# A change to a kernel

A Trainium2 kernel in raw Bass. Each change is traced through the code before it is run; then its result is given, and at the end why.

## The inputs

From the reference program:

~~~python
kernel_name = 'mk_prb_d1_jaxref_r8_dc11f1'
_drawn_inputs = setup_inputs
def setup_inputs(seed: int=0):
    np.random.seed(seed)
    _w = jnp.asarray
    def _L0_attn_setup():
        import jax, jax.numpy as jnp
        import numpy as np
        D_MODEL = 128
        SCALE = float(np.sqrt(D_MODEL))
        key = jax.random.key(seed)
        k1, k2, k3 = jax.random.split(key, 3)
        input_data = jax.random.normal(k1, (4, 256, D_MODEL), dtype=jnp.float32)
        qk = jax.random.normal(k2, (D_MODEL, D_MODEL), dtype=jnp.float32) / SCALE
        ov = jax.random.normal(k3, (D_MODEL, D_MODEL), dtype=jnp.float32) / SCALE
        return {'input_data': input_data, 'qk': qk, 'ov': ov}
    _L0_attn_in = _L0_attn_setup()
    def _L0_ffn_setup():
        import jax, jax.numpy as jnp
        import numpy as np
        B, S, D, F, E = (8, 128, 128, 512, 8)
        EPS = 1e-05
        key = jax.random.key(seed)
        ks = jax.random.split(key, 4)
        s = 0.02
        return {'input_features': jax.random.normal(ks[0], (B, S, D), jnp.float32), 'centroids': jax.random.normal(ks[1], (E, D), jnp.float32) * 0.1, 'ln_g': jnp.ones((E, D), jnp.float32), 'ln_b': jnp.zeros((E, D), jnp.float32), 'w1': jax.random.normal(ks[2], (E, D, F), jnp.float32) * s, 'b1': jnp.zeros((E, F), jnp.float32), 'w2': jax.random.normal(ks[3], (E, F, D), jnp.float32) * s, 'b2': jnp.zeros((E, D), jnp.float32)}
    _L0_ffn_in = _L0_ffn_setup()
    _d = {'L0_attn_input_data': _L0_attn_in['input_data'], 'L0_attn_qk': _L0_attn_in['qk'], 'L0_attn_ov': _L0_attn_in['ov'], 'L0_ffn_centroids': _L0_ffn_in['centroids'], 'L0_ffn_ln_g': _L0_ffn_in['ln_g'], 'L0_ffn_ln_b': _L0_ffn_in['ln_b'], 'L0_ffn_w1': _L0_ffn_in['w1'], 'L0_ffn_b1': _L0_ffn_in['b1'], 'L0_ffn_w2': _L0_ffn_in['w2'], 'L0_ffn_b2': _L0_ffn_in['b2']}
    _x0 = _d['L0_attn_input_data']
    _d['L0_attn_input_data'] = jax.random.normal(jax.random.fold_in(jax.random.key(seed), 1), (2, 2048, 128), dtype=_x0.dtype)
    del _x0
    return _d
def setup_inputs(seed=0):
    import zlib
    import numpy as np
    out = dict(_drawn_inputs(seed))
    spreads = {'L0_ffn_ln_g': (1.0, 0.6),
     'L0_ffn_ln_b': (0.0, 2.0),
     'L0_ffn_b1': (0.0, 0.635),
     'L0_ffn_b2': (0.0, 0.1)}
    factors = {}
    for name, (base, spread) in spreads.items():
        noise = np.random.default_rng([zlib.crc32(name.encode()), seed]).standard_normal(out[name].shape)
        drawn = base * np.exp(spread * noise) if base else spread * noise
        out[name] = jnp.asarray(drawn.astype(out[name].dtype))
    for name, factor in factors.items():
        out[name] = (out[name] * factor).astype(out[name].dtype)
    return out
~~~

## The kernel

This version passes the check below. Parts that the changes do not touch are left out, as marked.

~~~python
import concourse.bass as bass
from concourse import mybir
from contextlib import ExitStack
F32 = mybir.dt.float32
F16 = mybir.dt.float16
BF16 = mybir.dt.bfloat16
I32 = mybir.dt.int32
U8 = mybir.dt.uint8
U32 = mybir.dt.uint32
ALU = mybir.AluOpType
ACT = mybir.ActivationFunctionType
AX = mybir.AxisListType
P = 128
EPS = 1e-5
W_SCALE = 16.0
QK_SCALE = 64.0
# ... lines 17 to 20 left out
GT = 4
BG = 4
STEP0 = [0, 4, 12, 24]
STEPS = 40
# ... lines 25 to 28 left out
def maxima(b, g):
    return [("M", b, g, i, c) for c in range(g + 1) for i in range(GT)]
def spread(jobs, first, last, slots):
    n = last - first + 1
    for k, job in enumerate(jobs):
# ... lines 34 to 60 stand in the diff
        slots[27 + g].append(("V", 4 + g))
    slots[30].append(("BLK",))
    slots[32].append(("SIG",))
    order = pre
    for n in range(STEPS):
# ... lines 66 to 72 left out
BANKED = ("T", "Q", "V", "W1", "M", "SH", "AFF", "CNT")
def halves_of_first(order):
    done, open_e = [], None
    for job in order:
# ... lines 77 to 90 left out
    for k, job in enumerate(work):
# ... lines 92 to 94 left out
    slots = [[] for _ in range(STEPS)]
# ... lines 96 to 108 left out
def build(nc, x, qk, ov, cent, ln_g, ln_b, w1, b1, w2, b2, sorted_x, sorted_y, out):
    B, S, D = x.shape
    E, _, F = w1.shape
    assert D == P and B == 2 and S == BG * GT * P and E & (E - 1) == 0
    N = B * S
    NT = N // P
    GW = GT * P
    NG = N // GW
    BT = S // P
    FC = F // P
    FT = 2
    NS = NT + E - 1
    NP = (NS + FT - 1) // FT
# ... lines 122 to 132 stand in the diff
    x_t = x.rearrange("b (t p) d -> p (b t) d", p=P)
    out_t = out.rearrange("b (t p) d -> p (b t) d", p=P)
    with ExitStack() as ctx:
        def sb(name, shape, dt=F32):
            return ctx.enter_context(nc.sbuf_tensor(name, shape, dt))
        def sem(name):
            return ctx.enter_context(nc.semaphore(name))
        x_sb = sb("x_sb", [P, NT, P])
        xn = sb("xn", [P, NT, P])
        yg = xn
        kT_hi = sb("kT_hi", [P, N], F16)
# ... lines 144 to 165 stand in the diff
        ov_sb = sb("ov_sb", [P, P])
        ov_hi = sb("ov_hi", [P, P], F16)
        ov_lo = sb("ov_lo", [P, P], F16)
        U_sb = sb("U_sb", [P, P])
        G_hi = sb("G_hi", [P, P], F16)
        G_lo = sb("G_lo", [P, P], F16)
        A_e = sb("A_e", [P, E, P])
        ident = sb("ident", [P, P])
        ident16 = sb("ident16", [P, P], F16)
        minus16 = sb("minus16", [P, P], F16)
        CT = sb("CT", [P, P])
        onesf = sb("onesf", [P, P])
        ones16 = sb("ones16", [P, P], F16)
        upper = sb("upper", [P, P], F16)
        mask_qk = sb("mask_qk", [P, P], BF16)
        mask_kq = sb("mask_kq", [P, P], BF16)
# ... lines 182 to 188 stand in the diff
        nt = sb("nt", [P, NT])
        col0 = sb("col0", [P, NT])
        amax = sb("amax", [P, NT])
        eneg = sb("eneg", [P, NT])
        alpha = sb("alpha", [P, NT])
# ... lines 194 to 200 left out
        base = sb("base", [P, E])
# ... lines 202 to 207 left out
        tile_e = sb("tile_e", [1, NS + 4], I32)
        zero = sb("zero", [P, 2 * P], F16)
# ... lines 210 to 212 left out
        p_sb = sb("p_sb", [P, R, GW])
        p_hi = sb("p_hi", [P, R, GW], F16)
        p_lo = sb("p_lo", [P, R, GW], F16)
        inv_den = sb("inv_den", [P, GT])
        xs_sb = sb("xs_sb", [P, 2, FT, P])
        xs_n = sb("xs_n", [P, 2, FT, P])
        x2T = sb("x2T", [P, 2, 2, FT, P], F16)
        h_hi = sb("h_hi", [P, HB, FC * P], F16)
        h_lo = sb("h_lo", [P, HB, FC * P], F16)
        y_sb = sb("y_sb", [P, 2, FT * P])
        psum = ctx.enter_context(nc.psum_tensor("psum", [P, 8, 512], F32))
        bank = [psum[:, i, :] for i in range(8)]
# ... lines 225 to 231 stand in the diff
        s_zero = sem("s_zero")
        s_zeroed = sem("s_zeroed")
        s_c1p = sem("s_c1p")
        s_c1 = sem("s_c1")
        s_ovhi = sem("s_ovhi")
        s_ov = sem("s_ov")
        s_c2p = sem("s_c2p")
# ... lines 239 to 253 stand in the diff
        s_r2c = sem("s_r2c")
        s_r2 = sem("s_r2")
# ... lines 256 to 260 left out
        s_klo = sem("s_klo")
        s_qp = sem("s_qp")
        s_qhi = sem("s_qhi")
        s_qlo = sem("s_qlo")
# ... lines 265 to 270 stand in the diff
        s_w1lo = sem("s_w1lo")
        s_w2s = sem("s_w2s")
# ... lines 273 to 288 left out
        s_max = sem("s_max")
# ... lines 290 to 292 left out
        s_shift = sem("s_shift")
        s_sc = sem("s_sc")
        s_exp = sem("s_exp")
        s_plo = sem("s_plo")
        s_pv = sem("s_pv")
# ... lines 298 to 312 left out
        s_out = sem("s_out")
        SCORE = (0, 1, 2)
# ... lines 315 to 327 stand in the diff
                last_in_beside = dict(last_in)
        ALL = FIRST + BESIDE_FLAT + LAST
        nth = {kind: {job: k for k, job in enumerate(j for j in ALL if j[0] == kind)}
               for kind in ("T", "Q", "V", "W1", "M", "SH", "AFF", "W2", "BASE")}
        lns = [job[1:] for job in FIRST if job[0] == "ROW"]
        def freed(job):
# ... lines 334 to 340 stand in the diff
        def sums(b, g):
            return (5, 6) if b and g % 2 == 0 else (3, 4)
        sorted_rows = sorted_x.bitcast(F32)
        w1_bytes, w2_bytes, pick_bytes = (flat(t[:]).bitcast(U8) for t in (w1_hl, w2_hl, pick))
        def expert_tiles(of_bytes, e, n):
            return [of_bytes[:, bass.ds(e * (n * 2 * P) + c * 2 * P, 2 * P)].bitcast(F16) for c in range(n)]
        def tile(t, i):
# ... lines 348 to 353 stand in the diff
        def turned_at(m):
            return (m + 5) // 2 if m % 2 and m + 5 < 2 * NP else None
# ... lines 356 to 362 left out
        def _(sp):
            for g in range(NG):
                sp.dma_start(x_sb[:, g * GT:(g + 1) * GT, :], x_t[:, g * GT:(g + 1) * GT, :]).then_inc(s_xin[g], 16)
            for dst, src in ((b1_sb[0:E, :], b1), (b1_sb[E:2 * E, :], b1),
# ... lines 367 to 387 stand in the diff
            src = sorted_rows.rearrange("(k t p) d -> k p t d", p=P, t=FT)
            dst = sorted_y.rearrange("(k t p) d -> k p t d", p=P, t=FT)
            def load_sorted(k, u):
                sp.dma_start(xs_sb[:, u, :, :], src[k, :, :, :]).then_inc(s_xs[u], 16)
            def store_sorted(k, u):
                sp.wait_ge(s_ysb, k + 1)
# ... lines 394 to 402 left out
            for g in range(NG):
                sp.wait_ge(s_sum, g + 1)
                if g == NG - 1:
                    sp.wait_ge(s_att, NG)
                sp.dma_start(out_t[:, g * GT:(g + 1) * GT, :], x_sb[:, g * GT:(g + 1) * GT, :]).then_inc(s_out, 16)
            sp.wait_ge(s_out, 16 * NG)
# ... lines 409 to 460 stand in the diff
                          allow_small_or_imprecise_dtypes=True).then_inc(s_const, 1)
                pool.affine_select(out=upper[:], in_=onesf[:], compare_op=ALU.is_gt, fill=0.0, base=0,
                                   pattern=row, channel_multiplier=-1).then_inc(s_const, 1)
                pool.affine_select(out=ones16[:], in_=onesf[:], compare_op=ALU.is_ge, fill=0.0, base=0,
                                   pattern=row, channel_multiplier=0).then_inc(s_const, 1)
                pool.affine_select(out=ahead[:], in_=onesf[:, 0:E * E].rearrange("p (a b) -> p a b", b=E),
                                   compare_op=ALU.is_gt, fill=0.0, base=0, pattern=[[1, E], [-1, E]],
                                   channel_multiplier=0).then_inc(s_const, 1)
            def base_of(g):
                on = slice(g * GT, (g + 1) * GT)
                pool.wait_ge(*normalised(g))
                pool.tensor_tensor(out=x_sb[:, on, 1:P], in0=x_sb[:, on, 1:P], in1=xn[:, on, 1:P],
                                   op=ALU.add).then_inc(s_base, 1)
# ... lines 474 to 481 stand in the diff
                    e = job[1]
                    pool.wait_ge(s_w2hi, e + 1)
                    pool.tensor_tensor(out=w2_hl[:, e, F:2 * F], in0=w2_raw[:, e % RW, :], in1=w2_hl[:, e, 0:F],
                                       op=ALU.subtract).then_inc(s_w2lo, 1)
                if job[0] == "BASE":
                    base_of(job[1])
                if job[0] == "COL0":
                    pool.wait_ge(s_rs, len(lns))
# ... lines 490 to 508 left out
            for k in range(NP):
# ... lines 510 to 512 left out
                scale = xs_sb[:, u, :, 0:1].broadcast_to([P, FT, P - 1])
# ... lines 514 to 521 left out
            for i in range(NT):
                pool.indirect_dma_start(out=yg[:, i, :], out_offset=None, in_=sorted_y[0:NS * P, :],
                                        in_offset=bass.IndirectOffsetOnAxis(
# ... lines 525 to 531 stand in the diff
                        v.bn_stats(stats[:, t, :], x_sb[:, t, :]).then_inc(s_bn, 1)
                v.wait_ge(s_bn, g1 * GT)
# ... lines 534 to 561 stand in the diff
                                              ALU.subtract, ALU.mult)
# ... lines 563 to 581 stand in the diff
                aff = bank[bank_of["AFF", h]][:, 0:BT * E].rearrange("p (t e) -> p t e", e=E)
                n = 4 * h
                v.wait_ge(s_affp, h + 1)
                v.tensor_reduce(amax[:, on], aff, AX.X, ALU.max).then_inc(s_choose, 1)
                v.wait_ge(s_choose, n + 1)
                v.tensor_tensor(hit[:, on, :], aff, amax[:, on].unsqueeze(2).broadcast_to(wide),
                                ALU.is_equal).then_inc(s_aff, 1)
# ... lines 589 to 678 left out
            def work(job):
# ... lines 680 to 684 left out
                if kind == "C1":
                    v.wait_ge(s_ovhi, 1)
                    v.scalar_tensor_tensor(out=ov_lo[:], in0=bank[2][:, 0:P], scalar=QK_SCALE, in1=ov_hi[:],
                                           op0=ALU.mult, op1=ALU.subtract).then_inc(s_ov, 1)
                if kind == "C2":
                    v.wait_ge(s_ghi, 2)
                    v.scalar_tensor_tensor(out=G_lo[:], in0=bank[3][:, 0:P], scalar=QK_SCALE, in1=G_hi[:],
                                           op0=ALU.mult, op1=ALU.subtract).then_inc(s_fold, 1)
                    v.scalar_tensor_tensor(out=cent_lo[:], in0=bank[4][:, 0:E], scalar=QK_SCALE, in1=cent_hi[:],
# ... lines 694 to 704 stand in the diff
                    v.tensor_tensor(cols(kT_lo, g), bank[bank_of[job]][:], cols(kT_hi, g), ALU.subtract).then_inc(s_klo, 1)
                if kind == "Q":
                    g = job[1]
                    v.wait_ge(s_qhi, nth["Q"][job] + 1)
                    v.scalar_tensor_tensor(out=cols(qT_lo, g), in0=bank[bank_of[job]][:], scalar=1.0 / QK_SCALE,
# ... lines 710 to 722 stand in the diff
                if kind == "AFF":
                    choose_experts(job[1])
                if kind == "R2":
                    second_variances()
                if kind == "ROW2":
# ... lines 728 to 736 left out
            def turned(k, u):
                v.wait_ge(s_x2Thi, k + 1)
                hi, lo = (x2T[:, u, half, :, :].rearrange("p t d -> p (t d)") for half in range(2))
                v.tensor_tensor(lo, bank[TURN][:, 0:FT * P], hi, ALU.subtract).then_inc(s_x2T, 1)
            def lows(k):
                v.wait_ge(s_hhi, k + 1)
# ... lines 743 to 749 stand in the diff
                work(job)
            for k in range(2):
# ... lines 752 to 766 left out
        def _(a):
            for dst, src in ((small[0:8, :], cent), (small[8:16, :], ln_g), (small[16:24, :], ln_b),
                             (qk_sb[:], qk), (ov_sb[:], ov)):
                a.dma_start(dst, src).then_inc(s_win, 16)
            def exp_step(n):
# ... lines 772 to 790 stand in the diff
                        ins = a.activation(xn[:, t, 1:P], x_sb[:, t, 1:P], ACT.Identity, bias=mr[:, t:t + 1],
                                           scale=r1[:, t:t + 1])
                        if t % GT == GT - 1:
# ... lines 794 to 801 stand in the diff
                    a.activation(G_hi[:], bank[3][:, 0:P], ACT.Copy, scale=QK_SCALE).then_inc(s_ghi, 1)
# ... lines 803 to 814 stand in the diff
                    a.activation(cols(kT_hi, g), bank[bank_of[job]][:], ACT.Copy).then_inc(s_khi, 1)
                if kind == "Q":
# ... lines 817 to 826 stand in the diff
                    a.wait_ge(s_w1p, e + 1)
                    a.activation(w1_hl[:, e, 0:F], bank[bank_of[job]][:], ACT.Copy, scale=1.0 / W_SCALE).then_inc(s_w1hi, 1)
                if kind == "W1b":
                    e = job[1]
                    a.wait_ge(s_w1s, e + 1)
                    a.activation(w1_hl[:, e, F:2 * F], bank[bank_of["W1", e]][:], ACT.Copy, scale=1.0 / W_SCALE).then_inc(s_w1lo, 1)
# ... lines 833 to 882 left out
        def _(pe):
# ... lines 884 to 915 left out
            def affinities(job):
# ... lines 917 to 919 left out
                for t in range(BT):
                    hi, lo = (k[:, (h * BT + t) * P:(h * BT + t + 1) * P] for k in (kT_hi, kT_lo))
                    to = at[:, t * E:(t + 1) * E]
# ... lines 923 to 926 left out
            def counts(job):
                at = free_bank(job)
                pe.wait_ge(s_onehot, 2)
                mm(at[:, 0:NT * E], upper[:], flat(onehot16[:]), start=True, stop=False, skip_group_check=True)
                for t in range(NT):
                    to = at[:, (t + 1) * E:(NT + 1) * E].rearrange("p (t e) -> p t e", e=E)
                    m = mm(to, ones16[:], onehot16[:, t:t + 1, :].broadcast_to([P, NT - t, E]), start=False,
# ... lines 934 to 949 stand in the diff
            def max_unit(job):
                _, b, g, i, c = job
                at = free_bank(job)
                diag = c == g
                w = (i + 1) * P if diag else GW
                q = (b * BG + g) * GW + i * P
                k = b * S + c * GW
                pe.wait_ge(s_qhi, nth["Q"]["Q", b * BG + g] + 1)
# ... lines 958 to 961 left out
            def shift(job):
                k = job[1] * BG + job[2]
                at = free_bank(job)
# ... lines 965 to 968 left out
            def scores(n):
# ... lines 970 to 982 left out
                if diag:
                    m = mm(at[:, off:off + P], ident16[:], mask_kq[:], start=False, stop=True)
                m.then_inc(s_sc, 1)
            def weighted(n):
                b, g, j = step_of(n)
# ... lines 988 to 1011 stand in the diff
                    mm(bank[2][:, 0:P], CT[:], ov_sb[:], start=True, stop=True).then_inc(s_c1p, 1)
                if kind == "C2":
                    pe.wait_ge(s_c1, 2)
                    mm(bank[4][:, 0:E], CT[:], smallT[:, 0:E], start=True, stop=True)
                    mm(bank[3][:, 0:P], U_sb[:], CT[:], start=True, stop=True).then_inc(s_c2p, 1)
                    pe.wait_ge(s_const, N_EARLY)
# ... lines 1018 to 1060 left out
            def output(k, e):
# ... lines 1062 to 1071 left out
                for c in range(FC):
                    hi, lo = w[c], w[FC + c]
                    at = slice(c * P, (c + 1) * P)
# ... lines 1075 to 1084 left out
            stage = [0]
            for job in FIRST:
                work(job)
            pe.wait_ge(s_tile_e, 1)
# ... lines 1089 to 1094 stand in the diff
                turn(k, k)
            for k in range(HB):
                hidden(k, e[k])
            e += experts(HEAD, HALF - HEAD)
            pe.wait_ge(s_att, BG)
# ... lines 1100 to 1119 left out
def kernel(**inputs):
# ... lines 1121 to 1125 left out
    arrays, args = {}, []
# ... lines 1127 to 1130 left out
    B, S, D = inputs['L0_attn_input_data'].shape
    E = inputs['L0_ffn_w1'].shape[0]
# ... lines 1133 to 1139 left out
~~~

## The check

Each version is built for the chip and then run in the instruction-level simulator with its race detector on. The run must end, and the outputs must be finite and agree with the reference within bounds. A version can fail by a data race, a semaphore race, a deadlock, NaN or inf, wrong values, a read of memory that it has not written, or a refusal by the build. The simulator fills memory that was never written with NaN and refuses most reads of bytes that still belong to an earlier tile. The race detector takes semaphore waits and drains, with what follows from them, as order. Queue order serves between TensorE's matmuls and transposes, except in the row-tile case below; on another engine it does not order a compute instruction's write after an earlier compute instruction's read, whatever the distance. It also counts as data races, when nothing orders them, two engines on one PSUM bank and 32-partition quadrant, reads included; two matmuls from different row tiles of one tiling mode into one bank and quadrant; and two Pool instructions in which different Q7 cores both read or both write the same 16 partitions, the cores being counted from each operand's start partition. A wait on an engine's compute instruction covers its earlier compute instructions. Most reads of SBUF or PSUM bytes last written under another tensor's name are refused, padding included.

## Change 1, to the kernel above

~~~diff
--- before.py
+++ after.py
@@ -34,27 +34,28 @@
         slots[first + k * n // len(jobs)].append(job)
 def first_order():
     m00, m01, m02, m03 = (maxima(0, g) for g in range(BG))
-    pre = [("VAR", 0, 1), ("VAR", 1, 2), ("PICK",), ("ROW", 0, 1), ("C1",), ("VAR", 2, 4), ("ROW", 1, 2), ("C2",), ("T", 0)]
-    pre += [("T", 1), ("VAR", 4, 6), ("AE",), ("ROW", 2, 4), ("Q", 0), ("T", 2), ("VAR", 6, 8), ("ROW", 4, 6), ("V", 0)]
-    pre += [("T", 3), ("ROW", 6, 8), ("R2",), ("MISC",)] + m00
-    pre += [("Q", 1), ("BIAS",), ("SH", 0, 0), ("T", 4), ("W1", 0), ("V", 1)] + m01[:4]
-    pre += [("X", 0), ("T", 5), ("X", 1)] + m01[4:]
+    pre = [("VAR", 0, 1), ("VAR", 1, 2), ("C1",), ("ROW", 0, 1), ("C2",), ("T", 0), ("AE",), ("VAR", 2, 3), ("ROW", 1, 2)]
+    pre += [("Q", 0), ("BIAS",), ("T", 1), ("VAR", 3, 4), ("MISC",)] + m00 + [("ROW", 2, 3), ("W1", 0), ("V", 0)]
+    pre += [("SH", 0, 0), ("Q", 1), ("VAR", 4, 5), ("T", 2), ("W1", 1), ("ROW", 3, 4), ("X", 0)] + m01[:4]
+    pre += [("V", 1), ("VAR", 5, 6), ("T", 3), ("X", 1), ("W1", 2)] + m01[4:] + [("ROW", 4, 5), ("SH", 0, 1), ("VAR", 6, 7)]
+    pre += [("T", 4), ("W1", 3)]
     slots = [[] for _ in range(STEPS)]
-    slots[0] += [("AFF", 0), ("T", 6), ("W2", 0)]
-    slots[1] += [("SH", 0, 1), ("T", 7), ("W2", 1)]
-    slots[2] += [("ROW2",), ("AFF", 1), ("COL0",), ("W2", 2)]
-    slots[3] += [("Q", 2), ("CNT",), ("W2", 3)]
-    spread(m02, 4, 8, slots)
+    slots[0] += [("ROW", 5, 6), ("T", 5), ("VAR", 7, 8)]
+    slots[1] += [("ROW", 6, 7), ("AFF", 0)]
+    slots[2] += [("T", 6), ("ROW", 7, 8), ("R2",)]
+    slots[3] += [("T", 7), ("ROW2",), ("COL0",), ("W2", 0)]
+    slots[4] += [("AFF", 1), ("Q", 2)]
+    slots[5] += [("CNT",), ("V", 2)]
+    spread(m02, 5, 9, slots)
     slots[9] += [("SH", 0, 2)]
-    slots[5] += [("V", 2)]
     slots[7] += [("Q", 3)]
     spread(m03, 10, 20, slots)
     slots[21] += [("SH", 0, 3)]
     slots[11] += [("V", 3)]
+    for e in range(4, 8):
+        slots[4 * (e - 4) + 8].append(("W1", e))
     for e in range(1, 8):
-        slots[2 + 3 * e].append(("W1", e))
-    for e in range(4, 8):
-        slots[e].append(("W2", e))
+        slots[3 + e].append(("W2", e))
     for g in range(4):
         slots[4 + g].append(("BASE", g))
         slots[22 + g].append(("Q", 4 + g))
@@ -122,11 +123,12 @@
     HB = 3
     R = 3
     RW = 3
+    RW1 = 6
     SCALE = float(D) ** -0.5
     N_SMALL = 5
-    N_EARLY = 5
+    N_EARLY = 13
     BY_VECTOR = 2
-    N_CONST = N_EARLY + 13
+    N_CONST = N_EARLY + 8
     FIRST = first_order()
     BESIDE, LATE = middle_orders(NS)
     LAST = last_order(LATE)
@@ -144,22 +146,26 @@
         kT_lo = sb("kT_lo", [P, N], F16)
         qT_hi = sb("qT_hi", [P, N], F16)
         qT_lo = sb("qT_lo", [P, N], F16)
-        v_hi = sb("v_hi", [P, NT, P + 2], F16)
-        v_lo = sb("v_lo", [P, NT, P], F16)
-        w1_raw = sb("w1_raw", [P, RW, F])
+        v_full = sb("v_full", [P, BT, P + 1])
+        v_hi = sb("v_hi", [P, BT, P + 2], F16)
+        v_lo = sb("v_lo", [P, BT, P], F16)
+        w1_raw = sb("w1_raw", [P, RW1, F])
         w2_raw = sb("w2_raw", [P, RW, F])
         b1_sb = sb("b1_sb", [2 * E, F])
         b1_hi = sb("b1_hi", [2 * E, F], F16)
-        b1_hl = sb("b1_hl", [2 * E, F], F16)
+        b1_hl = sb("b1_hl", [P, F], F16)
+        lower_half = sb("lower_half", [P, 1])
+        choice = sb("choice", [P, E])
         pick = sb("pick", [P, E, P], F16)
-        pick_first = sb("pick_first", [2 * E, E, P], F16)
+        pick_first = sb("pick_first", [P, E, P], F16)
         w1_hl = sb("w1_hl", [P, E, 2 * F], F16)
         w2_hl = sb("w2_hl", [P, E, 2 * F], F16)
         b2_sb = sb("b2_sb", [2 * E, P])
         b2_hi = sb("b2_hi", [2 * E, P], F16)
         b2_hl = sb("b2_hl", [P, P], F16)
         small = sb("small", [3 * 8, P])
-        smallT = sb("smallT", [P, 3 * 8])
+        smallT = sb("smallT", [P, E])
+        gainT = sb("gainT", [P, 2 * E])
         cent_hi = sb("cent_hi", [P, E], F16)
         cent_lo = sb("cent_lo", [P, E], F16)
         qk_sb = sb("qk_sb", [P, P])
@@ -182,7 +188,8 @@
         stats = sb("stats", [P, NT, 6])
         mv = sb("mv", [P, NT, 2])
         ve = sb("ve", [P, NT])
-        sq = sb("sq", [P, NT])
+        eps = sb("eps", [P, 1])
+        logs = sb("logs", [P, NT])
         r1 = sb("r1", [P, NT])
         r2 = sb("r2", [P, NT])
         mr = sb("mr", [P, NT])
@@ -225,7 +232,7 @@
         s_xin = [sem(f"s_xin{g}") for g in range(NG)]
         s_win = sem("s_win")
         s_bias = sem("s_bias")
-        s_w1l = [sem(f"s_w1l{u}") for u in range(RW)]
+        s_w1l = [sem(f"s_w1l{u}") for u in range(RW1)]
         s_w2l = [sem(f"s_w2l{u}") for u in range(RW)]
         s_core = sem("s_core")
         s_const = sem("s_const")
@@ -239,15 +246,15 @@
         s_ghi = sem("s_ghi")
         s_fold = sem("s_fold")
         s_bhi = sem("s_bhi")
-        s_blo = sem("s_blo")
+        s_pick = sem("s_pick")
         s_bhl = sem("s_bhl")
         s_A = sem("s_A")
-        s_Ae = sem("s_Ae")
         s_bn = sem("s_bn")
         s_ln = sem("s_ln")
         s_rs = sem("s_rs")
         s_aggr = sem("s_aggr")
         s_var = sem("s_var")
+        s_log = sem("s_log")
         s_root = sem("s_root")
         s_xnv = sem("s_xnv")
         s_xna = sem("s_xna")
@@ -265,6 +272,7 @@
         s_vp = sem("s_vp")
         s_vhi = sem("s_vhi")
         s_vlo = sem("s_vlo")
+        s_vfull = sem("s_vfull")
         s_w1p = sem("s_w1p")
         s_w1hi = sem("s_w1hi")
         s_w1s = sem("s_w1s")
@@ -315,13 +323,17 @@
         HIDDEN = (0, 1, 2)
         OUTPUT = (3, 4)
         TURN = 5
+        EARLY = (3, 4)
         BESIDE_FLAT = [job for jobs in BESIDE for job in jobs]
         bank_of, job_in_front, last_in = {}, {}, {}
-        for jobs, ring in ((FIRST, (5, 6, 7)), (BESIDE_FLAT, (6, 7)), (LAST, (7,))):
-            for k, job in enumerate(j for j in jobs if j[0] in BANKED):
+        early = [job for job in FIRST[:FIRST.index(("P", 0))] if job[0] == "W1"]
+        for jobs, ring in ((early, EARLY), (FIRST, (5, 6, 7)), (BESIDE_FLAT, (6, 7)), (LAST, (7,))):
+            for k, job in enumerate(j for j in jobs if j[0] in BANKED and j not in bank_of):
                 at = ring[k % len(ring)]
                 bank_of[job], job_in_front[job] = at, last_in.get(at)
                 last_in[at] = job
+            if jobs is early:
+                last_early = [last_in[at] for at in EARLY]
             if jobs is FIRST:
                 last_in_first = dict(last_in)
             if jobs is BESIDE_FLAT:
@@ -334,7 +346,9 @@
             kind, args = job[0], job[1:]
             if kind == "CNT":
                 return s_placed, 1
-            return {"T": s_klo, "Q": s_qlo, "V": s_vlo, "W1": s_w1lo, "M": s_max, "SH": s_shift,
+            if kind == "V":
+                return (s_vfull, args[0] + 1) if args[0] < BG else (s_vlo, args[0] - BG + 1)
+            return {"T": s_klo, "Q": s_qlo, "W1": s_w1lo, "M": s_max, "SH": s_shift,
                     "AFF": s_aff}[kind], nth[kind][job] + 1
         def normalised(g):
             return (s_xnv, g + 1) if g < BY_VECTOR else (s_xna, g + 1 - BY_VECTOR)
@@ -348,6 +362,8 @@
             return t[:, i, :]
         def cols(t, g):
             return t[:, g * GW:(g + 1) * GW]
+        def column(t):
+            return t.rearrange("p t o -> p (t o)")
         def wait(eng, s, n):
             if n > 0:
                 eng.wait_ge(s, n)
@@ -367,21 +383,22 @@
                              (b2_sb[0:E, :], b2), (b2_sb[E:2 * E, :], b2)):
                 sp.dma_start(dst, src).then_inc(s_bias, 16)
             def load_w1(e):
-                wait(sp, s_w1p, e - RW + 1)
-                sp.dma_start(w1_raw[:, e % RW, :], w1[e, :, :]).then_inc(s_w1l[e % RW], 16)
+                wait(sp, s_w1p, e - RW1 + 1)
+                sp.dma_start(w1_raw[:, e % RW1, :], w1[e, :, :]).then_inc(s_w1l[e % RW1], 16)
             def load_w2(e):
                 wait(sp, s_w2lo, e - RW + 1)
                 sp.dma_start(w2_raw[:, e % RW, :].rearrange("p (c d) -> p c d", d=P),
                              w2[e, :, :].rearrange("(c p) d -> p c d", p=P)).then_inc(s_w2l[e % RW], 16)
+            for e in range(RW1):
+                load_w1(e)
             for e in range(RW):
-                load_w1(e)
                 load_w2(e)
             sp.wait_ge(s_zero, 1)
             sp.dma_start(sorted_x[0:NP * FT * P, :].rearrange("(p a) d -> p a d", p=P),
                          zero[:, :].unsqueeze(1).broadcast_to([P, NP * FT, 2 * P])).then_inc(s_zeroed, 16)
             for job in FIRST:
-                if job[0] == "W1" and job[1] + RW < E:
-                    load_w1(job[1] + RW)
+                if job[0] == "W1" and job[1] + RW1 < E:
+                    load_w1(job[1] + RW1)
                 if job[0] == "W2" and job[1] + RW < E:
                     load_w2(job[1] + RW)
             sp.wait_ge(s_scat, 16 * NT)
@@ -409,52 +426,50 @@
         @block.gpsimd
         def _(pool):
             row = [[1, P]]
+            pool.memset(eps[:], EPS).then_inc(s_core, 1)
             pool.memset(onesf[:], 1.0).then_inc(s_core, 1)
-            pool.wait_ge(s_core, 1)
+            pool.wait_ge(s_core, 2)
             pool.affine_select(out=ident[:], in_=onesf[:], compare_op=ALU.is_equal, fill=0.0, base=0,
                                pattern=row, channel_multiplier=-1).then_inc(s_core, 1)
-            pool.wait_ge(s_core, 2)
+            pool.wait_ge(s_core, 3)
             pool.affine_select(out=CT[:], in_=ident[:], compare_op=ALU.is_gt, fill=-1.0, base=0,
                                pattern=[[0, P]], channel_multiplier=1).then_inc(s_core, 1)
-            pool.wait_ge(s_core, 3)
+            pool.wait_ge(s_core, 4)
             pool.affine_select(out=CT[:], in_=CT[:], compare_op=ALU.is_gt, fill=0.0, base=0,
                                pattern=row, channel_multiplier=0).then_inc(s_core, 1)
             pool.memset(xn[:, :, 0:1], 1.0).then_inc(s_core, 1)
             pool.memset(zero[:], 0.0).then_inc(s_zero, 1)
+            pool.memset(lower_half[:], W_SCALE).then_inc(s_const, 1)
+            pool.memset(b1_hl[:], 0.0).then_inc(s_const, 1)
+            pool.memset(b2_hl[:], 0.0).then_inc(s_const, 1)
+            pool.wait_ge(s_const, 1)
+            pool.affine_select(out=lower_half[:], in_=lower_half[:], compare_op=ALU.is_ge, fill=0.0, base=-E,
+                               pattern=[[0, 1]], channel_multiplier=1).then_inc(s_const, 1)
+            pool.tensor_tensor(out=choice[:], in0=ident[:, 0:E], in1=ident[:, E:2 * E], op=ALU.add).then_inc(s_const, 1)
+            pool.memset(pick_first[:], 0.0).then_inc(s_const, 1)
+            pool.wait_ge(s_const, 6)
+            pool.tensor_scalar(pick_first[:, :, 0:1], choice[:].unsqueeze(2), W_SCALE, None, ALU.mult).then_inc(s_const, 1)
+            pool.wait_ge(s_zero, 1)
+            pool.affine_select(out=minus16[:], in_=zero[:, 0:P], compare_op=ALU.not_equal, fill=-W_SCALE, base=0,
+                               pattern=row, channel_multiplier=-1).then_inc(s_const, 1)
             pool.affine_select(out=ident16[:], in_=onesf[:], compare_op=ALU.is_equal, fill=0.0, base=0,
                                pattern=row, channel_multiplier=-1).then_inc(s_const, 1)
-            pool.wait_ge(s_zero, 1)
             pool.affine_select(out=mask_qk[:], in_=zero[:, 0:P], compare_op=ALU.is_ge, fill=MASK, base=0,
                                pattern=[[-1, P]], channel_multiplier=1).then_inc(s_const, 1)
             pool.affine_select(out=mask_kq[:], in_=zero[:, 0:P], compare_op=ALU.is_ge, fill=MASK, base=0,
                                pattern=row, channel_multiplier=-1).then_inc(s_const, 1)
             pool.memset(neg_max[:], 0.0).then_inc(s_const, 1)
-            pool.memset(v_hi[:, :, P:P + 1], QK_SCALE).then_inc(s_const, 1)
+            pool.memset(v_full[:, :, P:P + 1], QK_SCALE).then_inc(s_const, 1)
             def gains():
-                pool.wait_ge(s_c1, 2)
-                for e in range(E):
-                    pool.tensor_scalar(A_e[:, e, :], CT[:], smallT[:, e + E:e + E + 1], W_SCALE * W_SCALE,
-                                       ALU.mult, ALU.mult).then_inc(s_A, 1)
-                for e in range(E):
-                    pool.wait_ge(s_A, e + 1)
-                    pool.tensor_scalar(A_e[:, e, 0:1], smallT[:, e + 2 * E:e + 2 * E + 1],
-                                       W_SCALE * W_SCALE, None, ALU.mult).then_inc(s_Ae, 1)
-            def picks():
-                pool.memset(pick[:], 0.0).then_inc(s_const, 1)
-                pool.memset(b2_hl[:], 0.0).then_inc(s_const, 1)
-                n = N_EARLY + 2
-                pool.wait_ge(s_const, n)
-                for k, first_row in enumerate((0, -E)):
-                    pool.affine_select(out=pick[0:2 * E, :, :], in_=pick[0:2 * E, :, :], compare_op=ALU.not_equal, fill=W_SCALE,
-                                       base=first_row, pattern=[[-1, E], [0, P]], channel_multiplier=1).then_inc(s_const, 1)
-                    pool.wait_ge(s_const, n + 1 + k)
-                pool.affine_select(out=pick_first[:], in_=pick[0:2 * E, :, :], compare_op=ALU.is_equal, fill=0.0, base=0,
-                                   pattern=[[0, E], [1, P]], channel_multiplier=0).then_inc(s_const, 1)
+                pool.wait_ge(s_c1, 3)
+                wide = [P, E, P]
+                pool.tensor_tensor(out=A_e[:], in0=CT[:].unsqueeze(1).broadcast_to(wide),
+                                   in1=gainT[:, 0:E].unsqueeze(2).broadcast_to(wide), op=ALU.mult).then_inc(s_A, 1)
+                pool.wait_ge(s_A, 1)
+                pool.tensor_copy(A_e[:, :, 0:1], gainT[:, E:2 * E].unsqueeze(2)).then_inc(s_A, 1)
             def routing_constants():
-                for dst, value in ((xs_n[:, :, :, 0:1], 1.0), (tile_e[:], 0)):
+                for dst, value in ((v_hi[:, :, P:P + 1], QK_SCALE), (xs_n[:, :, :, 0:1], 1.0), (tile_e[:], 0)):
                     pool.memset(dst, value).then_inc(s_const, 1)
-                pool.affine_select(out=minus16[:], in_=zero[:, 0:P], compare_op=ALU.not_equal, fill=-W_SCALE, base=0,
-                                   pattern=row, channel_multiplier=-1).then_inc(s_const, 1)
                 pool.iota(rank_w[:], pattern=[[-1, E]], base=E, channel_multiplier=0,
                           allow_small_or_imprecise_dtypes=True).then_inc(s_const, 1)
                 pool.iota(slot[:], pattern=[[1, NS], [0, E]], base=0, channel_multiplier=0,
@@ -474,8 +489,6 @@
             for job in FIRST:
                 if job[0] == "AE":
                     gains()
-                if job[0] == "PICK":
-                    picks()
                 if job[0] == "MISC":
                     routing_constants()
                 if job[0] == "W2":
@@ -525,7 +538,18 @@
                                             ap=pos[:, i:i + 1], axis=0)).then_inc(s_gath[i // GT], 16)
         @block.vector
         def _(v):
-            def statistics(g0, g1):
+            def ln_link(ins):
+                ln_steps[0] += 1
+                ins.then_inc(s_ln, 1)
+                v.wait_ge(s_ln, ln_steps[0])
+            ln_steps = [0]
+            def newton(r, var, a):
+                ln_link(v.scalar_tensor_tensor(out=nt[:, a], in0=var, scalar=EPS, in1=r[:, a], op0=ALU.add, op1=ALU.mult))
+                ln_link(v.scalar_tensor_tensor(out=nt[:, a], in0=nt[:, a], scalar=-0.5, in1=r[:, a], op0=ALU.mult,
+                                               op1=ALU.mult))
+                return v.scalar_tensor_tensor(out=r[:, a], in0=nt[:, a], scalar=1.5, in1=r[:, a], op0=ALU.add,
+                                              op1=ALU.mult)
+            def variances(g0, g1):
                 for g in range(g0, g1):
                     v.wait_ge(s_xin[g], 16)
                     for t in range(g * GT, (g + 1) * GT):
@@ -534,28 +558,12 @@
                 for t in range(g0 * GT, g1 * GT):
                     ins = v.bn_aggr(mv[:, t, :], stats[:, t, :])
                 ins.then_inc(s_aggr, 1)
-            def ln_link(ins):
-                ln_steps[0] += 1
-                ins.then_inc(s_ln, 1)
-                v.wait_ge(s_ln, ln_steps[0])
-            ln_steps = [0]
-            def inverse_root(r, var_eps, a):
-                ln_link(v.tensor_tensor(nt[:, a], r[:, a], r[:, a], ALU.mult))
-                ln_link(v.tensor_tensor(nt[:, a], nt[:, a], var_eps, ALU.mult))
-                ln_link(v.tensor_scalar(nt[:, a], nt[:, a], -0.5, 1.5, ALU.mult, ALU.add))
-            def variances(g0, g1):
-                statistics(g0, g1)
-                v.wait_ge(s_aggr, lns.index((g0, g1)) + 1)
-                a = slice(g0 * GT, g1 * GT)
-                v.tensor_scalar(ve[:, a], mv[:, a, 1:2].rearrange("p t o -> p (t o)"), EPS, None,
-                                ALU.add).then_inc(s_var, 1)
             def rows(g0, g1):
                 a = slice(g0 * GT, g1 * GT)
                 v.wait_ge(s_root, lns.index((g0, g1)) + 1)
-                ln_link(v.reciprocal(r1[:, a], sq[:, a]))
-                inverse_root(r1, ve[:, a], a)
+                last = newton(r1, column(mv[:, a, 1:2]), a)
                 if g0 < BY_VECTOR:
-                    v.tensor_tensor(r1[:, a], r1[:, a], nt[:, a], ALU.mult).then_inc(s_rs, 1)
+                    last.then_inc(s_rs, 1)
                     v.wait_ge(s_rs, lns.index((g0, g1)) + 1)
                     for t in range(g0 * GT, g1 * GT):
                         ins = v.tensor_scalar(xn[:, t, 1:P], x_sb[:, t, 1:P], mv[:, t, 0:1], r1[:, t:t + 1],
@@ -563,19 +571,16 @@
                         if t % GT == GT - 1:
                             ins.then_inc(s_xnv, 1)
                 else:
-                    ln_link(v.tensor_tensor(r1[:, a], r1[:, a], nt[:, a], ALU.mult))
-                    v.scalar_tensor_tensor(out=mr[:, a], in0=mv[:, a, 0:1].rearrange("p t o -> p (t o)"), scalar=-1.0,
+                    ln_link(last)
+                    v.scalar_tensor_tensor(out=mr[:, a], in0=column(mv[:, a, 0:1]), scalar=-1.0,
                                            in1=r1[:, a], op0=ALU.mult, op1=ALU.mult).then_inc(s_rs, 1)
             def second_variances():
                 v.wait_ge(s_rs, len(lns))
-                ln_link(v.tensor_tensor(r2[:], r1[:], r1[:], ALU.mult))
-                ln_link(v.tensor_tensor(r2[:], r2[:], mv[:, :, 1:2].rearrange("p t o -> p (t o)"), ALU.mult))
-                v.tensor_scalar(ve[:], r2[:], EPS, None, ALU.add).then_inc(s_var, 1)
+                ln_link(v.tensor_tensor(ve[:], r1[:], r1[:], ALU.mult))
+                v.tensor_tensor(ve[:], ve[:], column(mv[:, :, 1:2]), ALU.mult).then_inc(s_var, 1)
             def second_roots():
                 v.wait_ge(s_root, len(lns) + 1)
-                ln_link(v.reciprocal(r2[:], sq[:]))
-                inverse_root(r2, ve[:], slice(0, NT))
-                v.tensor_tensor(r2[:], r2[:], nt[:], ALU.mult).then_inc(s_r2, 1)
+                newton(r2, ve[:], slice(0, NT)).then_inc(s_r2, 1)
             def choose_experts(h):
                 on = slice(h * BT, (h + 1) * BT)
                 wide = [P, BT, E]
@@ -694,11 +699,11 @@
                                            op0=ALU.mult, op1=ALU.subtract).then_inc(s_fold, 1)
                 if kind == "BIAS":
                     v.wait_ge(s_bhi, 2)
-                    v.wait_ge(s_const, N_EARLY + 2)
-                    v.scalar_tensor_tensor(out=b1_hl[:], in0=b1_sb[:], scalar=W_SCALE, in1=b1_hi[:],
-                                           op0=ALU.mult, op1=ALU.subtract).then_inc(s_blo, 1)
+                    v.wait_ge(s_const, 3)
+                    v.scalar_tensor_tensor(out=b1_hl[0:2 * E, :], in0=b1_sb[:], scalar=W_SCALE, in1=b1_hi[:],
+                                           op0=ALU.mult, op1=ALU.subtract).then_inc(s_bhl, 1)
                     v.scalar_tensor_tensor(out=b2_hl[0:2 * E, :], in0=b2_sb[:], scalar=W_SCALE, in1=b2_hi[:],
-                                           op0=ALU.mult, op1=ALU.subtract).then_inc(s_blo, 1)
+                                           op0=ALU.mult, op1=ALU.subtract).then_inc(s_bhl, 1)
                 if kind == "T":
                     g = job[1]
                     v.wait_ge(s_khi, g + 1)
@@ -710,13 +715,17 @@
                                            in1=cols(qT_hi, g), op0=ALU.mult, op1=ALU.subtract).then_inc(s_qlo, 1)
                 if kind == "V":
                     g = job[1]
-                    on = slice(g * GT, (g + 1) * GT)
-                    v.wait_ge(s_vhi, nth["V"][job] + 1)
-                    v.tensor_tensor(v_lo[:, on, :], bank[bank_of[job]][:].rearrange("p (t d) -> p t d", d=P),
-                                    v_hi[:, on, 0:P], ALU.subtract).then_inc(s_vlo, 1)
+                    at = bank[bank_of[job]][:].rearrange("p (t d) -> p t d", d=P)
+                    if g < BG:
+                        v.wait_ge(s_vp, nth["V"][job] + 1)
+                        v.tensor_copy(v_full[:, g * GT:(g + 1) * GT, 0:P], at).then_inc(s_vfull, 1)
+                    else:
+                        on = slice((g - BG) * GT, (g - BG + 1) * GT)
+                        v.wait_ge(s_vhi, g - BG + 1)
+                        v.tensor_tensor(v_lo[:, on, :], at, v_hi[:, on, 0:P], ALU.subtract).then_inc(s_vlo, 1)
                 if kind == "M":
                     reduce_unit(job)
-                if kind == "X" and job[1] >= stage[0] * STEPS + 2:
+                if kind == "X" and job[1] >= STEPS + 2:
                     weights_low(job[1] - 2)
                 if kind == "QT":
                     quotients(job[1], job[2])
@@ -743,7 +752,6 @@
                 v.scalar_tensor_tensor(out=h_lo[:, k % HB, :], in0=bank[HIDDEN[k % HB]], scalar=0.0,
                                        in1=h_hi[:, k % HB, :], op0=ALU.max, op1=ALU.subtract).then_inc(s_hlo, 1)
             stage = [0]
-            v.wait_ge(s_core, 5)
             for job in FIRST:
                 if job[0] == "AFF" and job[1] == 0:
                     v.wait_ge(s_const, N_CONST)
@@ -772,19 +780,26 @@
                 off, u = offset(n), n % R
                 a.wait_ge(s_sc, n + 1)
                 wait(a, s_pv, n + 1 - R)
-                wait(a, s_plo, n + 1 - R)
+                wait(a, s_plo, n + 1 - R - STEPS)
                 src = bank[SCORE[n % R]][:, off:GW]
-                a.activation(p_hi[:, u, off:GW], src, ACT.Exp, scale=SCALE)
+                if n >= STEPS:
+                    a.activation(p_hi[:, u, off:GW], src, ACT.Exp, scale=SCALE)
                 a.activation(p_sb[:, u, off:GW], src, ACT.Exp, scale=SCALE).then_inc(s_exp, 1)
             def work(job):
                 kind = job[0]
                 if kind == "VAR":
-                    on = slice(job[1] * GT, job[2] * GT)
-                    a.wait_ge(s_var, lns.index(job[1:]) + 1)
-                    a.activation(sq[:, on], ve[:, on], ACT.Sqrt).then_inc(s_root, 1)
+                    k, on = lns.index(job[1:]), slice(job[1] * GT, job[2] * GT)
+                    if k == 0:
+                        a.wait_ge(s_core, 1)
+                    a.wait_ge(s_aggr, k + 1)
+                    a.activation(logs[:, on], column(mv[:, on, 1:2]), ACT.Ln, bias=eps[:]).then_inc(s_log, 1)
+                    a.wait_ge(s_log, k + 1)
+                    a.activation(r1[:, on], logs[:, on], ACT.Exp, scale=-0.5).then_inc(s_root, 1)
                 if kind == "R2":
-                    a.wait_ge(s_var, len(lns) + 1)
-                    a.activation(sq[:], ve[:], ACT.Sqrt).then_inc(s_root, 1)
+                    a.wait_ge(s_var, 1)
+                    a.activation(logs[:], ve[:], ACT.Ln, bias=eps[:]).then_inc(s_log, 1)
+                    a.wait_ge(s_log, len(lns) + 1)
+                    a.activation(r2[:], logs[:], ACT.Exp, scale=-0.5).then_inc(s_root, 1)
                 if kind == "ROW" and job[1] >= BY_VECTOR:
                     a.wait_ge(s_rs, lns.index(job[1:]) + 1)
                     for t in range(job[1] * GT, job[2] * GT):
@@ -794,8 +809,9 @@
                             ins.then_inc(s_xna, 1)
                 if kind == "C1":
                     a.wait_ge(s_c1p, 1)
-                    a.activation(smallT[:], bank[0][:, 0:24], ACT.Copy).then_inc(s_c1, 1)
                     a.activation(U_sb[:], bank[1][:, 0:P], ACT.Copy).then_inc(s_c1, 1)
+                    a.activation(smallT[:], bank[0][:, 0:E], ACT.Copy).then_inc(s_c1, 1)
+                    a.activation(gainT[:], bank[0][:, E:3 * E], ACT.Copy, scale=W_SCALE * W_SCALE).then_inc(s_c1, 1)
                     a.activation(ov_hi[:], bank[2][:, 0:P], ACT.Copy, scale=QK_SCALE).then_inc(s_ovhi, 1)
                 if kind == "C2":
                     a.wait_ge(s_c2p, 1)
@@ -803,12 +819,11 @@
                     a.activation(cent_hi[:], bank[4][:, 0:E], ACT.Copy, scale=QK_SCALE).then_inc(s_ghi, 1)
                 if kind == "BIAS":
                     a.wait_ge(s_bias, 16 * 4)
-                    a.activation(b1_hi[:], b1_sb[:], ACT.Copy, scale=W_SCALE).then_inc(s_bhi, 1)
-                    a.activation(b2_hi[:], b2_sb[:], ACT.Copy, scale=W_SCALE).then_inc(s_bhi, 1)
-                    a.wait_ge(s_blo, 2)
-                    a.wait_ge(s_bhi, 2)
-                    a.activation(b1_hl[0:E, :], b1_hi[0:E, :], ACT.Copy).then_inc(s_bhl, 1)
-                    a.activation(b2_hl[0:E, :], b2_hi[0:E, :], ACT.Copy).then_inc(s_bhl, 1)
+                    a.wait_ge(s_const, 5)
+                    a.activation(b1_hi[:], b1_sb[:], ACT.Copy, scale=lower_half[0:2 * E, :]).then_inc(s_bhi, 1)
+                    a.activation(b2_hi[:], b2_sb[:], ACT.Copy, scale=lower_half[0:2 * E, :]).then_inc(s_bhi, 1)
+                    a.activation(pick[:], choice[:].unsqueeze(2).broadcast_to([P, E, P]), ACT.Copy,
+                                 scale=W_SCALE).then_inc(s_pick, 1)
                 if kind == "T":
                     g = job[1]
                     a.wait_ge(s_tp, g + 1)
@@ -817,10 +832,11 @@
                     g = job[1]
                     a.wait_ge(s_qp, nth["Q"][job] + 1)
                     a.activation(cols(qT_hi, g), bank[bank_of[job]][:], ACT.Copy, scale=1.0 / QK_SCALE).then_inc(s_qhi, 1)
-                if kind == "V":
+                if kind == "V" and job[1] >= BG:
                     g = job[1]
                     a.wait_ge(s_vp, nth["V"][job] + 1)
-                    a.activation(v_hi[:, g * GT:(g + 1) * GT, 0:P],
+                    on = slice((g - BG) * GT, (g - BG + 1) * GT)
+                    a.activation(v_hi[:, on, 0:P],
                                  bank[bank_of[job]][:].rearrange("p (t d) -> p t d", d=P), ACT.Copy).then_inc(s_vhi, 1)
                 if kind == "W1":
                     e = job[1]
@@ -934,16 +950,18 @@
                            stop=(t == NT - 1), skip_group_check=True)
                 m.then_inc(s_cnt, 1)
             def first_matrix(job):
-                e, u = job[1], job[1] % RW
+                e, u = job[1], job[1] % RW1
                 at = free_bank(job)
-                pe.wait_ge(s_Ae, e + 1)
-                pe.wait_ge(s_bhl, 2)
-                pe.wait_ge(s_const, N_EARLY + 5)
-                pe.wait_ge(s_w1l[u], 16 * (e // RW + 1))
+                if job in early:
+                    pe.wait_ge(s_fold, 2)
+                pe.wait_ge(s_A, 2)
+                pe.wait_ge(s_bhl, 1)
+                pe.wait_ge(s_const, 7)
+                pe.wait_ge(s_w1l[u], 16 * (e // RW1 + 1))
                 mm(at[:], A_e[:, e, :], w1_raw[:, u, :], start=True, stop=False)
                 mm(at[:], pick_first[:, e, :], b1_hl[:], start=False, stop=True).then_inc(s_w1p, 1)
             def first_matrix_low(e):
-                pe.wait_ge(s_const, N_CONST)
+                pe.wait_ge(s_const, 8)
                 pe.wait_ge(s_w1hi, e + 1)
                 mm(bank[bank_of["W1", e]][:], minus16[:], w1_hl[:, e, 0:F], start=False, stop=True,
                    skip_group_check=True).then_inc(s_w1s, 1)
@@ -988,24 +1006,34 @@
                 u, k, kt = n % R, b * BG + g, b * BT + j
                 to = [bank[sums(b, g)[i // 2]][:, i % 2 * (P + 1):(i % 2 + 1) * (P + 1)] for i in range(GT)]
                 live = range(offset(n) // P, GT)
+                if n == 0:
+                    for front in last_early:
+                        pe.wait_ge(*freed(front))
                 if j == 0:
                     wait(pe, s_att, k - 1 if b and g else k)
                 if j % GT == 0:
-                    pe.wait_ge(s_vlo, nth["V"]["V", kt // GT] + 1)
+                    pe.wait_ge(*freed(("V", kt // GT)))
                 pe.wait_ge(s_exp, n + 1)
+                last = j == g * GT + GT - 1
+                if b == 0:
+                    for i in live:
+                        m = mm(to[i], p_sb[:, u, i * P:(i + 1) * P], v_full[:, j, :], start=(j == 0 and i % 2 == 0),
+                               stop=last, skip_group_check=True)
+                    m.then_inc(s_pv, 1)
+                    return
                 for i in live:
                     w = p_hi[:, u, i * P:(i + 1) * P]
-                    mm(to[i], w, v_hi[:, kt, 0:P + 1], start=(j == 0 and i % 2 == 0), stop=False, skip_group_check=True)
-                    mm(to[i][:, 0:P], w, v_lo[:, kt, :], start=False, stop=False, skip_group_check=True)
-                pe.wait_ge(s_plo, n + 1)
+                    mm(to[i], w, v_hi[:, j, 0:P + 1], start=(j == 0 and i % 2 == 0), stop=False, skip_group_check=True)
+                    mm(to[i][:, 0:P], w, v_lo[:, j, :], start=False, stop=False, skip_group_check=True)
+                pe.wait_ge(s_plo, n + 1 - STEPS)
                 for i in live:
-                    m = mm(to[i], p_lo[:, u, i * P:(i + 1) * P], v_hi[:, kt, 0:P + 1], start=False,
-                           stop=(j == g * GT + GT - 1), skip_group_check=True)
+                    m = mm(to[i], p_lo[:, u, i * P:(i + 1) * P], v_hi[:, j, 0:P + 1], start=False,
+                           stop=last, skip_group_check=True)
                 m.then_inc(s_pv, 1)
             def work(job):
                 kind = job[0]
                 if kind == "C1":
-                    pe.wait_ge(s_core, 5)
+                    pe.wait_ge(s_core, 6)
                     pe.wait_ge(s_win, 16 * N_SMALL)
                     pe.transpose(bank[0][:, 0:24], small[:], ident[0:24, 0:24])
                     mm(bank[1][:, 0:P], qk_sb[:], CT[:], start=True, stop=True)
@@ -1089,6 +1117,8 @@
             e = experts(0, HEAD)
             pe.wait_ge(*freed(last_in_first[TURN]))
             pe.wait_ge(s_w2lo, E)
+            pe.wait_ge(s_pick, 1)
+            pe.wait_ge(s_bhl, 2)
             pe.wait_ge(s_w1lo, E)
             pe.wait_ge(s_exp, STEPS)
             for k in range(2):
~~~

### Trace

1. Hunks in order.
 - `first_order`: single-group `VAR`/`ROW` jobs; C1, C2, AE and W1 0-3 move early; `PICK` goes.
 - Constants: `RW1 = 6`, `N_EARLY = 13`, `N_CONST = N_EARLY + 8`.
 - Buffers: `v_full` fp32; halved `v_hi`/`v_lo`; `lower_half`, `choice`, `gainT`, `eps`, `logs`; `b1_hl` and `pick_first` on P rows.
 - Semaphores `s_pick`, `s_log`, `s_vfull` come; `s_blo`, `s_Ae` go.
 - Bank rings: early W1 on banks 3, 4; `freed` splits V.
 - SP: w1 ring of six.
 - Pool: constants, and `gains` as two instructions.
 - Vector: `newton`, BIAS, V, X; the `s_core` wait is removed.
 - ACT: Ln/Exp roots, `gainT`, BIAS, pick, `p_hi` only from step 40.
 - PE: W1 waits, fp32 weighted sums for b = 0, two late waits.

2. Pool counts. `s_core`: eps 1, onesf 2, ident 3, CT 4, CT 5, xn 6. The waits at 2, 3 and 4 precede the reads of onesf, ident and CT, and PE's C1 waits for 6. `s_const`: lower_half 1, b1_hl 2, b2_hl 3, select 4, choice 5, pick_first memset 6, its column 7, minus16 8, ident16 9, masks 10 and 11, neg_max 12, v_full column 13. That equals `N_EARLY`. MISC adds three memsets, two iotas and three selects: 21 = `N_CONST`. All of the first 13 precede the job loop and wait only on Pool's own semaphores, so PE's `s_const, N_EARLY` in C2 is met. The in-place select waits for 1 and the pick_first column for 6; choice reads ident after `s_core, 3`.

3. Bias values. `base=-E` with multiplier 1 keeps 16 for p >= 8 and writes 0 below. `b1_hi` is then 0 in rows 0-7 and f16(16·b1) in rows 8-15. `b1_hl = 16·b1 - b1_hi` gives the high half in rows 0-7 and the remainder in rows 8-15. `choice[p, e]` is 1 at p = e and p = 8 + e, so the matmul adds both halves. Rows 16-127 are zeroed at count 3, and Vector waits `s_const, 3`. ACT waits 5 before lower_half and choice. Its scale is a per-partition operand, which the Trainium skill's ScalarE page allows. The readers close too: `s_bhl, 1` and `s_const, 7` for W1, `s_bhl, 2` and `s_pick, 1` for the later output.

4. Gains. `gainT` holds bank 0 columns 8-23 times 256. `A_e` is CT times gains, then column 0 is replaced after `s_A, 1`; W1 waits `s_A, 2`. Is CT ordered for this Pool read? `s_c1, 3` follows `s_c1p`, which PE raises after `s_core, 6`. C2 needs only U_sb and smallT, the first two of the three increments. It writes banks 3 and 4 while ACT still reads banks 0 and 2, so nothing collides. Later `s_ghi` and `s_fold` cover those reads before scores use banks 0-2.

5. Roots. With `lns` = (0,1)...(7,8), VAR k raises `s_aggr` to k+1; ACT forms ln(var+eps), waits `s_log, k+1`, and writes r1. Vector waits `s_root, k+1`. `newton` gives nt = (var+eps)·r, then -0.5·nt·r, then (nt+1.5)·r: the right step. Both links that write `nt` are waited through `ln_link`. Does R2's `logs[:]` overwrite unordered Exp reads? `s_var, 1` comes after Vector's `s_rs` of 8, which follows all eight roots. `ve` and `r2` have single writers before their readers. Eps is covered by `s_core, 1` at k = 0.

6. Does dropping Vector's `s_core, 5` unorder xn? C1 now precedes ROW 0, and its `s_ovhi` follows `s_c1p` and PE's `s_core, 6`. The bytes are disjoint in any case.

7. Order of jobs. ROW g precedes T g for all eight: T5 in slot 0 after ROW 5, T6 in slot 2 after ROW 6 (slot 1), T7 in slot 3 after ROW 7 (slot 2). AFF 0 in slot 1 has T0-T3; AFF 1 in slot 4 has T4-T7; CNT is in slot 5. R2 follows ROW 7 and VAR 7. Q2 in slot 4 precedes m02 in slots 5-9, and SH 0 2 is in slot 9. V 2 in slot 5 and V 3 in slot 11 precede steps 12 and 24. W2 stays ascending.

8. W1 ring. Loads 0-5 go at once; load 6 waits `s_w1p >= 1` and load 7 `>= 2`, so slots 0 and 1 have been read. Job e waits 16·(e//6+1): 16 for 5, 32 for 6 and 7.

9. Early banks. W1 0-3 take 3, 4, 3, 4. The first two wait `s_fold, 2`, after Vector's C2 reads; W1 2 and 3 wait `s_w1lo` 1 and 2. P 0 waits `s_w1lo` for W1 2 and 3. Could W1b 3 come after P 0 on PE, making a cycle? The generator lines of `order` and the body of `halves_of_first` are left out. Slot 0 holds the banked job T 5, a natural point to close W1 3 if slot jobs precede P 0. No cycle is shown, but this remains a risk.

10. Weighted sums for b = 0. p_sb and v_full are both fp32, and each output is 129 columns, two per bank. Only i = 0 and 2 start at j = 0; the skill's PSUM page says later groups in disjoint columns then find clear bits and overwrite. Vector copies V 0-3 after `s_vp`, PE waits `s_vfull`, and column P is covered by `N_EARLY`. For b = 1 index j runs 0-15 in the halved buffers, and the v_hi column is memset in MISC, which Vector's `N_CONST` wait at AFF orders.

11. `s_plo`. Weights_low now starts at X 42 with step 40. PE waits n-39: 1 at n = 40 and 40 at n = 79. ACT waits n-42: 1 at n = 43, which is weights_low(40). Steps 40-42 reuse p_sb slots after `s_pv` n-2, PE's last read. Would steps 38 and 39 still get a weights_low? The old test `stage[0] * STEPS + 2` fits X 40 and 41 closing the first stage, and the new bound excludes those. A separate tail call, if any, is in lines left out.

12. Space. w1_raw grows by 6144 B; v_full's 8256 B equals the 4160 + 4096 B saved. The rest is a few hundred bytes. Listed buffers come to roughly 190 KB against about 208 KiB.

13. Weighing. Counts, values and waits agree wherever printed. The riskiest new access is the early W1 in banks 3 and 4 against C2 and P 0, closed by `pe.wait_ge(s_fold, 2)` and the `last_early` waits. What remains is the unseen placing of W1b 3 and the step tail. The forecast is a pass.

Verdict before the run: it passes the check (chance of passing: 77 in 100).

### Result

The version passed the check.

## Why change 1 passed

A near version deadlocked:

~~~text
DeadlockException: Deadlock detected!
simulate(): machine quiescent with 16 timeline(s) still parked — deadlock:
  Core 0: PE waits for ACT, ACT waits for PE.
  Core 0: PE is stuck at I-2591 (Matmult, kernel.py:998): s_shift (Sem183) is 2 and must be >= 3. ACT I-1575 (Activation, kernel.py:858) would add 1, but comes 2 instructions after I-1572, where ACT is stuck; 5 more instructions would add to it.
  Core 0: ACT is stuck at I-1572 (EventSemaphore, just before kernel.py:787): s_sc (Sem184) is 12 and must be >= 13. PE I-2593 (Matmult, kernel.py:1000) would add 1, but comes 2 instructions after I-25
~~~

From that version to this one:

~~~diff
--- before.py
+++ after.py
@@ -47,6 +47,6 @@
     slots[4] += [("AFF", 1), ("Q", 2)]
     slots[5] += [("CNT",), ("V", 2)]
-    spread(m02, 6, 9, slots)
-    slots[10] += [("SH", 0, 2)]
+    spread(m02, 5, 9, slots)
+    slots[9] += [("SH", 0, 2)]
     slots[7] += [("Q", 3)]
     spread(m03, 10, 20, slots)
~~~

The likeliest break is the group 2 shift against the group's first score step. `STEP0 = [0, 4, 12, 24]` starts group 2 at step 12, so PE's scores for step 12 need the third shift of batch 0, and ACT's `exp_step` for that step waits `a.wait_ge(s_sc, n + 1)`, that is 13. The line that keeps this right is `slots[9] += [("SH", 0, 2)]`, fed by `spread(m02, 5, 9, slots)`.

`pre` already holds X 0 and X 1, so scores seem to run two steps ahead: slot 10 follows X 12, slot 9 precedes it. The loop that places X is left out, but the near version's run fits. With the shift in `slots[10]`, PE stops where `s_shift` is 2 and needs 3, while ACT stops in `exp_step`, just before its activation into `p_sb`, at `s_sc` 12 needing 13. ACT's increment of `s_shift` is two instructions behind that stop, and PE's increment of `s_sc` is two behind PE's.

In the passing version the twelve m02 jobs fall in slots 5 to 9, the last in slot 9 ahead of the shift, because `spread` runs first. Q 2 in slot 4 precedes them. The rule comes from the code and the message: each queue is in order, so a job must stand before the job that waits for its result when its increment would otherwise come behind a wait that depends on it, as with `s_shift` on ACT here.

On a chip. No chip run of this version is shown, and a pass in the simulator leaves that open.

The trace in hindsight. The forecast was right, but the deciding place was passed over. Step 7 has "SH 0 2 is in slot 9", which is true, yet never set against X 12, which waits for that shift.

Step 12 says "roughly 190 KB"; the printed buffers add to about 182 KB, with others left out. Step 5's "`ve` and `r2` have single writers" is not so: `second_variances` writes `ve` twice, and `r2` is written by ACT's Exp and then by `newton` on Vector. The `ln_link` wait and Vector's `s_root` wait order those writes.

Step 9's placing of W1b 3, step 11's reading of the old `stage[0]` test and step 4's cover for banks 0 to 2 rested on left-out lines. The pass settles W1b 3 and the tail of steps 38 and 39 for the simulator. The other printed counts hold on recount: `s_const` 13 and 21, `s_core` 6, `s_plo` 1 to 40, and the w1 ring's 16 and 32.

To carry over. When jobs move between slots of a software-pipelined order, check each job against the first step that waits for its result on every in-order queue, counting the steps by which that consumer is issued ahead of its slot.
